# A change to a kernel

A Trainium2 kernel in raw Bass. Each change is traced through the code before it is run; then its result is given, and at the end why.

## The inputs

From the reference program:

~~~python
kernel_name = 'mk_rec_standalone_d1_rec_r8_b0fd76'
_drawn_inputs = setup_inputs
def setup_inputs(seed: int=0):
    np.random.seed(seed)
    _w = jnp.asarray
    def _rec_inputs():
        import jax
        import jax.numpy as jnp
        _rk = jax.random.key(seed)
        r_x = -0.000104943 + 0.999951 * jax.random.normal(jax.random.fold_in(_rk, 1), (512, 64, 768), jnp.float32)
        r_D = jax.random.randint(jax.random.fold_in(_rk, 2), (512,), 0, 4, jnp.int32)
        return (r_x, r_D)
    r_x, r_D = _rec_inputs()
    def _L0_rec_setup():
        import jax, jax.numpy as jnp
        import numpy as np
        B, L, DM, H, E, HD = (512, 64, 768, 4, 8, 384)
        EPS = 1e-05
        key = jax.random.key(seed)
        ks = jax.random.split(key, 10)
        s = lambda k, sh: jax.random.normal(k, sh, jnp.float32) * 0.02
        return dict(x=jax.random.normal(ks[0], (B, L, DM), jnp.float32), D=jax.random.randint(ks[1], (B,), 0, H), aw=s(ks[2], (DM,)), gW1=s(ks[3], (H, DM, HD)), gb1=jnp.zeros((H, HD), jnp.float32), gW2=s(ks[4], (H, HD, E)), gb2=jnp.zeros((H, E), jnp.float32), eW1=s(ks[5], (E, DM, DM)), eb1=jnp.zeros((E, DM), jnp.float32), bn1_g=jnp.ones((E, DM), jnp.float32), bn1_b=jnp.zeros((E, DM), jnp.float32), eW2=s(ks[6], (E, DM, HD)), eb2=jnp.zeros((E, HD), jnp.float32), bn2_g=jnp.ones((E, HD), jnp.float32), bn2_b=jnp.zeros((E, HD), jnp.float32), hW=s(ks[7], (H, HD, 2)), hb=jnp.zeros((H, 2), jnp.float32))
    _L0_rec_all = _L0_rec_setup()
    _L0_rec_in = {k: v for k, v in _L0_rec_all.items() if k in ('aw', 'gW1', 'gb1', 'gW2', 'gb2', 'eW1', 'eb1', 'bn1_g', 'bn1_b', 'eW2', 'eb2', 'bn2_g', 'bn2_b', 'hW', 'hb')}
    del _L0_rec_all
    return {'r_x': r_x, 'r_D': r_D, 'L0_rec_aw': _L0_rec_in['aw'], 'L0_rec_gW1': _L0_rec_in['gW1'], 'L0_rec_gb1': _L0_rec_in['gb1'], 'L0_rec_gW2': _L0_rec_in['gW2'], 'L0_rec_gb2': _L0_rec_in['gb2'], 'L0_rec_eW1': _L0_rec_in['eW1'], 'L0_rec_eb1': _L0_rec_in['eb1'], 'L0_rec_bn1_g': _L0_rec_in['bn1_g'], 'L0_rec_bn1_b': _L0_rec_in['bn1_b'], 'L0_rec_eW2': _L0_rec_in['eW2'], 'L0_rec_eb2': _L0_rec_in['eb2'], 'L0_rec_bn2_g': _L0_rec_in['bn2_g'], 'L0_rec_bn2_b': _L0_rec_in['bn2_b'], 'L0_rec_hW': _L0_rec_in['hW'], 'L0_rec_hb': _L0_rec_in['hb']}
def setup_inputs(seed=0):
    import zlib
    import numpy as np
    out = dict(_drawn_inputs(seed))
    spreads = {'L0_rec_gb1': (0.0, 0.8),
     'L0_rec_gb2': (0.0, 2.0),
     'L0_rec_eb1': (0.0, 0.8),
     'L0_rec_bn1_g': (1.0, 0.6),
     'L0_rec_bn1_b': (0.0, 0.8),
     'L0_rec_eb2': (0.0, 2.0),
     'L0_rec_bn2_g': (1.0, 0.6),
     'L0_rec_bn2_b': (0.0, 2.0),
     'L0_rec_hb': (0.0, 2.0)}
    factors = {'r_x': 8.0,
     'L0_rec_aw': 8.0,
     'L0_rec_gW1': 8.0,
     'L0_rec_gW2': 8.0,
     'L0_rec_eW1': 8.0,
     'L0_rec_eW2': 8.0,
     'L0_rec_hW': 2.767}
    for name, (base, spread) in spreads.items():
        noise = np.random.default_rng([zlib.crc32(name.encode()), seed]).standard_normal(out[name].shape)
        drawn = base * np.exp(spread * noise) if base else spread * noise
        out[name] = jnp.asarray(drawn.astype(out[name].dtype))
    for name, factor in factors.items():
        out[name] = (out[name] * factor).astype(out[name].dtype)
    return out
~~~

## The kernel

This version passes the check below. Parts that the changes do not touch are left out, as marked.

~~~python
from contextlib import ExitStack
import concourse.bass as bass
from concourse import mybir
F32 = mybir.dt.float32
F32R = mybir.dt.float32r
BF16 = mybir.dt.bfloat16
I32 = mybir.dt.int32
ALU = mybir.AluOpType
ACT = mybir.ActivationFunctionType
AX = mybir.AxisListType
P = 128
EPS = 1e-05
BN_SCALE = float((1.0 + EPS) ** -0.5)
CHUNK = 256
CG = 4
ROUND_TILES = 8
RING_ROUNDS = 4
BLOCK_ROUNDS = 8
RAW = 4
SPLIT = 3
AHEAD = 2
KU = 3
MT = 3
UNIT_COLS = MT * P
WIN = 30
LOW = 32
ZB = 4
IN_FLIGHT = 4
NATIVE = 3
THIRDS = 3
def rec_kernel(nc, x, D, aw, gW1, gb1, gW2, gb2, eW1, eb1, bn1_g, bn1_b, eW2, eb2, bn2_g, bn2_b, hW, hb, out):
    B, L, DM = x.shape
    H, _, HD = gW1.shape
    E = eW1.shape[0]
    KT = DM // P
    HT = HD // P
    NCH = B // CHUNK
    CB = CHUNK // P
    NBLK = B // P
    ROUNDS = NBLK * BLOCK_ROUNDS
# ... lines 41 to 45 left out
    with ExitStack() as ctx:
        def sb(name, shape, dt=F32):
            return ctx.enter_context(nc.sbuf_tensor(name, shape, dt))
        def psum(name, shape):
            return ctx.enter_context(nc.psum_tensor(name, shape, F32))
        def sem(name):
            return ctx.enter_context(nc.semaphore(name))
        PANELS = []
# ... lines 54 to 61 left out
        UNITS = [(c, kind, q, half) for c, kind, q in PANELS for half in range(2)]
        SLOTS = len(UNITS)
        PANEL_AT = {p: n for n, p in enumerate(PANELS)}
        def is_native(c, q):
            return c == 0 and q < NATIVE
        def panel_of(c, kind, q):
            return PANEL_AT[(c, kind, q)]
        def unit_of(c, kind, q, half):
            return 2 * PANEL_AT[(c, kind, q)] + half
        def is_split(u):
            c, kind, q, _ = UNITS[u]
            return kind != "c" or not is_native(c, q)
        SPLITS = []
        for u in range(SLOTS):
            SPLITS.append((SPLITS[-1] if SPLITS else 0) + is_split(u))
        SPLIT_UNITS = [u for u in range(SLOTS) if is_split(u)]
        def raw_slot(u):
            return (SPLITS[u] - 1) % RAW
        def split_slot(u):
            return (SPLITS[u] - 1) % SPLIT
        def tiles(panel, m):
            return MT * panel + m + 1
        SPLIT_EXPERTS = [(c, q) for c in range(NCH) for q in range(E) if not is_native(c, q)]
        SPLIT_EXPERT_AT = {e: n for n, e in enumerate(SPLIT_EXPERTS)}
        def h1_count(c, q, panel):
            return 2 * SPLIT_EXPERT_AT[(c, q)] + panel + 1
        def before_expert(c, q):
            if q:
                return c, q - 1
            return (c - 1, E - 1) if c else None
        def h1_slot(c, q, panel):
            at = unit_of(c, "ab"[panel], q, 1) + 2
            if panel == 0 and q and not is_native(c, q - 1):
                at = max(at, unit_of(c, "c", q - 1, 0) + 2)
            return min(at, unit_of(c, "c", q, panel) - 1)
# ... lines 97 to 100 left out
        ADD_SLOT = {unit_of(c, "c", q, 1) + 2: (c, q) for c in range(NCH) for q in range(E) if (c, q) != (NCH - 1, E - 1)}
        PICK_SLOT = {unit_of(c, "c", q, 0): (c, q) for c in range(NCH) for q in range(E)}
        def gate_at(c):
            return unit_of(c, "g", 0, 0)
        GATE_LOGITS, GATE_COPY, GATE_PICK, GATE_NORM, GATE_SET = (
            {gate_at(c) + n: c for c in range(NCH)} for n in (2 * H, 2 * H + 1, 2 * H + 2, 2 * H + 3, 2 * H + 4))
        HEAD_SLOT = gate_at(1) + 2 * H + 4
        FIRST_ROUNDS = CB * BLOCK_ROUNDS
        SLOT_THIRD = THIRDS * FIRST_ROUNDS + 1
        def to_score(third):
            return range(3 * third, min(3 * third + 3, ROUND_TILES))
        BLOCK_SLOT = {THIRDS * (BLOCK_ROUNDS * (b + 1) + 1) - SLOT_THIRD: b for b in range(CB, NBLK)}
# ... lines 113 to 134 left out
        with nc.sbuf_tensor("w2raw", [P, 2, KU, UNIT_COLS], F32) as w2raw:
# ... lines 136 to 142 left out
        gb2_bc = sb("gb2_bc", [P, H, E])
        hb_bc = sb("hb_bc", [P, H, 2])
# ... lines 145 to 165 left out
        gW2_rows, hW_rows = w2_flat[:, 0:P * E], w2_flat[:, P * E:P * (E + 2)]
        D_i, D_f = (w2_flat[0:NBLK, P * (E + n):P * (E + n + 1)] for n in (2, 3))
        hid_b = w2raw[:, :, :, :].rearrange("p a k n -> p (a k n)")[:, 0:KT * CHUNK].rearrange("p (t n) -> p t n", t=KT)
        prm = h1[:, 0, 0:2 * P].rearrange("p (a n) -> p a n", a=2)
        prm_rows = h2[:, 0, 0:2 * P].rearrange("p (a n) -> p a n", a=2)
        glogit = rows[:, 0:CHUNK]
        gsel = rows[:, CHUNK:CHUNK + CB * H * E].rearrange("p (b h e) -> p b h e", b=CB, h=H)
        feat_ps = psum("feat_ps", [P, 2, 512])
        z_ps = psum("z_ps", [P, ZB, 512])
# ... lines 175 to 180 left out
        prm_loaded = sem("prm_loaded")
# ... lines 182 to 187 left out
        zeroed = sem("zeroed")
# ... lines 189 to 192 left out
        params_ready = sem("params_ready")
        scored = sem("scored")
        summed = sem("summed")
        pen_ready = sem("pen_ready")
# ... lines 197 to 207 left out
        feat_turned = sem("feat_turned")
        feat_hi_ready = sem("feat_hi_ready")
        feat_ready = sem("feat_ready")
        hi_ready = sem("hi_ready")
        lo_ready = sem("lo_ready")
# ... lines 213 to 238 left out
        def x_count(r):
            return 16 * (r // RING_ROUNDS + 1)
        def wait_unit_used(eng, u):
            if u % 2 == 0:
                eng.wait_ge(half_used, u // 2 + 1)
            else:
                eng.wait_ge(z_ready, tiles(u // 2, MT - 1))
        def wait_loaded(eng, u):
            _, _, q, half = UNITS[u]
            if is_split(u):
                eng.wait_ge(w_loaded[raw_slot(u)], 16 * ((SPLITS[u] - 1) // RAW + 1))
            else:
                eng.wait_ge(w2_loaded[half], 16 * (q + 1))
        N1, N2 = E * KT, E * HT
        GW2_AT = 2 * P
        HW_AT = GW2_AT + H * HT * E
        D_AT = HW_AT + H * HT * 2
        PRM_LOADS = 12
        def hidden(head, m):
            return (h1, hid_b)[head // 2][:, HT * (head % 2) + m, :]
        def turned_feat(b, g):
            return (z_ps if b < CB else feat_ps)[:, g, 0:KU * P]
        block = ctx.enter_context(nc.Block())
        @block.sync
        def _(sp):
            def load_round(r):
                if r == FIRST_ROUNDS:
                    for u in range(AHEAD):
                        sp.wait_ge(w_loaded[u], 16)
                if r >= RING_ROUNDS:
                    sp.wait_ge(feat_added, r + 1 - RING_ROUNDS)
                for j in range(CG):
                    rr, jj = divmod(r * CG + j - IN_FLIGHT, CG)
                    if rr >= 0:
                        sp.wait_ge(x_loaded[rr % RING_ROUNDS][jj], x_count(rr))
                    b, rb = divmod(r, BLOCK_ROUNDS)
                    sp.dma_start(xring[:, r % RING_ROUNDS, j, :, :],
                                 x_v[b, rb, :, j, :, :]).then_inc(x_loaded[r % RING_ROUNDS][j], 16)
            for r in range(RING_ROUNDS):
                load_round(r)
            sp.wait_ge(zeroed, 1)
            for a, at, src in ((0, 0, eb1), (0, N1, bn1_g), (0, 2 * N1, eb2), (1, 0, bn1_b), (1, N1, bn2_g),
                               (1, N1 + N2, bn2_b), (1, N1 + 2 * N2, gb1)):
                src = src.rearrange("e (m p) -> (e m) p", p=P)
                sp.dma_start(prm_rows[at:at + src.shape[0], a, :], src).then_inc(prm_loaded, 16)
            sp.dma_start(D_i.bitcast(I32), D.rearrange("(b p) -> b p", p=P)).then_inc(prm_loaded, 16)
            sp.dma_start(gW2_rows, gW2.rearrange("h (m p) e -> (h m) (p e)", p=P)).then_inc(prm_loaded, 16)
            sp.dma_start(hW_rows, hW.rearrange("h (m p) c -> (h m) (p c)", p=P)).then_inc(prm_loaded, 16)
            sp.dma_start(gb2_bc[:, :, :], gb2.partition_broadcast(P)).then_inc(prm_loaded, 16)
            sp.dma_start(hb_bc[:, :, :], hb.partition_broadcast(P)).then_inc(prm_loaded, 16)
            for r in range(RING_ROUNDS, ROUNDS):
                load_round(r)
            sp.wait_ge(out_ready, NCH)
            sp.dma_start(out.rearrange("(b p) c -> p b c", p=P), out_sb[:, :, :]).then_inc(stored, 16)
            sp.wait_ge(stored, 16)
        @block.gpsimd
        def _(pool):
            nc.gpsimd.memset(ident[:, :], 0.0).then_inc(ident_zero, 1)
            pool.wait_ge(ident_zero, 1)
            nc.gpsimd.affine_select(out=ident[:, :], in_=ident[:, :], compare_op=ALU.not_equal, fill=1.0,
                                    base=0, pattern=[[-1, P]], channel_multiplier=1).then_inc(ident_ready, 1)
            for u in range(SLOTS):
                c, kind, q, half = UNITS[u]
                if u in (0, 2):
                    r = FIRST_ROUNDS - 1
                    pool.wait_ge(x_loaded[r % RING_ROUNDS][CG - 2 if u == 0 else CG - 1], x_count(r))
                ks = slice(KU * half, KU * half + KU)
                if kind == "g":
                    src = gW1_v[q, :, ks, :]
                elif kind == "c":
                    src = eW2_v[q, :, ks, :]
                else:
                    cols = UNIT_COLS * (kind == "b")
                    src = eW1_v[q, :, ks, cols:cols + UNIT_COLS]
                if is_split(u):
                    if SPLITS[u] > RAW:
                        pool.wait_ge(lo_ready, SPLITS[u] - RAW)
                    pool.dma_start(wraw[:, raw_slot(u), :, :], src).then_inc(w_loaded[raw_slot(u)], 16)
                else:
                    if q == 0:
                        pool.wait_ge(logits_ready, 1)
                    else:
                        wait_unit_used(pool, unit_of(c, "c", q - 1, half))
                    pool.dma_start(w2raw[:, half, :, :], src).then_inc(w2_loaded[half], 16)
        @block.scalar
        def _(act):
            act.dma_start(aw_bc[:, :], aw.partition_broadcast(P)).then_inc(aw_loaded, 16)
            def split_hi(u):
                if u >= SLOTS or not is_split(u):
                    return
                wait_loaded(act, u)
                if SPLITS[u] > SPLIT:
                    wait_unit_used(act, SPLIT_UNITS[SPLITS[u] - 1 - SPLIT])
                nc.scalar.activation(whi[:, split_slot(u), :, :], wraw[:, raw_slot(u), :, :],
                                     ACT.Copy).then_inc(hi_ready, 1)
            def sum_rows(r, ts):
                for t in ts:
                    j, i = divmod(t, 2)
                    if i == 0:
                        act.wait_ge(x_loaded[r % RING_ROUNDS][j], x_count(r))
                    at = r * ROUND_TILES + t
                    if at >= 2:
                        act.wait_ge(summed, at - 1)
                    if t == 0 and r >= 2:
                        act.wait_ge(mask_ready, r - 1)
                    nc.scalar.activation(copy_out[:, t % 2, :], xring[:, r % RING_ROUNDS, j, i, :], ACT.Copy,
                                         accum_out=rowsum[:, r % 2, t:t + 1]).then_inc(summed, 1)
            def softmax_exp(r):
                act.wait_ge(max_ready, r + 1)
                for h in range(2):
                    last = nc.scalar.activation(prob[0:ROUND_TILES, h, :], soft_ps[0:ROUND_TILES, L * h:L * h + L], ACT.Exp,
                                                bias=neg_max[:, r % 2, h:h + 1], accum_out=expsum[:, h:h + 1])
                last.then_inc(exp_ready, 1)
            def place_probs(r):
                act.wait_ge(prob_turned, r + 1)
                if r:
                    act.wait_ge(feat_added, r)
                for h in range(2):
                    p = slice(L * h, L * h + L)
                    last = nc.scalar.activation(pwin[p, :, WIN + h], soft_ps[p, P:P + ROUND_TILES], ACT.Copy)
                last.then_inc(pwin_ready, 1)
            def copy_rows(b):
                act.wait_ge(feat_added, (b + 1) * BLOCK_ROUNDS)
                nc.scalar.activation(rows[:, 0:DM // 2], feat_ps[:, 0, 0:DM // 2], ACT.Copy).then_inc(rows_a, 1)
            def features_hi(b, g):
                act.wait_ge(feat_turned, 2 * b + g + 1)
                c, j = divmod(b, CB)
                nc.scalar.activation(feat_hi[:, c, KU * g:KU * g + KU, P * j:P * j + P],
                                     turned_feat(b, g).rearrange("p (k n) -> p k n", k=KU),
                                     ACT.Copy).then_inc(feat_hi_ready, 1)
            def read_tile(panel, m, dest, col, scaled):
                act.wait_ge(z_ready, tiles(panel, m))
                src = z_ps[:, (MT * panel + m) % ZB, 0:CHUNK]
                if scaled:
                    ins = nc.scalar.activation(dest, src, ACT.Relu, bias=bias[:, col:col + 1], scale=scale[:, col:col + 1])
                else:
                    ins = nc.scalar.activation(dest, src, ACT.Relu, bias=bias[:, col:col + 1])
                ins.then_inc(z_read, 1)
            def read_h1(c, q, half, ms):
                panel = panel_of(c, "ab"[half], q)
                before = before_expert(c, q)
                if ms[0] == 0 and (q == 0 or before is not None):
                    if q == 0:
                        act.wait_ge(logits_ready, c + 1)
                    elif is_native(*before):
                        wait_unit_used(act, unit_of(before[0], "c", before[1], half))
                    else:
                        act.wait_ge(h1_ready, h1_count(*before, half))
                for m in ms:
                    t = MT * half + m
                    read_tile(panel, m, h1[:, t, :], KT * q + t, True)
            def read_h2(c, q, ms):
                if ms[0] == 0:
                    if q:
                        act.wait_ge(rep_added, E * c + q)
                    elif c:
                        act.wait_ge(rep_added, E * c)
                    else:
                        act.wait_ge(params_ready, 1)
                for m in ms:
                    read_tile(panel_of(c, "c", q), m, h2[:, m, :], N1 + HT * q + m, True)
            def read_gate(c, head, ms):
                if ms[0] == 0 and head % 2 == 0:
                    if not c:
                        act.wait_ge(params_ready, 1)
                    elif head == 0:
                        act.wait_ge(h1_ready, h1_count(c - 1, E - 1, 1))
                    else:
                        wait_unit_used(act, unit_of(c - 1, "c", E - 1, 1))
                for m in ms:
                    read_tile(panel_of(c, "g", head), m, hidden(head, m), N1 + N2 + HT * head + m, False)
            def read_panel(u, ms):
                c, kind, q, half = UNITS[u]
                if half == 0:
                    return
                if kind == "g":
                    read_gate(c, q, ms)
                elif kind == "c":
                    read_h2(c, q, ms)
                else:
                    read_h1(c, q, "ab".index(kind), ms)
            def gate_exp(c):
                act.wait_ge(gmax_ready, c + 1)
                for b in range(CB):
                    last = nc.scalar.activation(gexp[:, b, :], gl[:, b, :], ACT.Exp, bias=gmax[:, b:b + 1],
                                                accum_out=gsum[:, b:b + 1])
                last.then_inc(gexp_ready, 1)
            def head_exp(c):
                act.wait_ge(omax_ready, c + 1)
                for b in range(CB):
                    last = nc.scalar.activation(oexp[:, b, :], ol[:, b, :], ACT.Exp, bias=omax[:, b:b + 1],
                                                accum_out=osum[:, b:b + 1])
                last.then_inc(oexp_ready, 1)
            for r in range(FIRST_ROUNDS):
                sum_rows(r, range(0, 4))
                if r:
                    softmax_exp(r - 1)
                sum_rows(r, range(4, 5))
                if r == BLOCK_ROUNDS + 1:
                    copy_rows(0)
                sum_rows(r, range(5, 7))
                if r:
                    place_probs(r - 1)
                sum_rows(r, range(7, ROUND_TILES))
                if r == BLOCK_ROUNDS + 1:
                    for g in range(2):
                        features_hi(0, g)
            softmax_exp(FIRST_ROUNDS - 1)
            split_hi(0)
            place_probs(FIRST_ROUNDS - 1)
            split_hi(1)
            sum_rows(FIRST_ROUNDS, to_score(0))
            copy_rows(1)
            for g in range(2):
                features_hi(1, g)
            for s in range(SLOTS):
                r, third = divmod(SLOT_THIRD + s, THIRDS)
                if s - 1 in BLOCK_SLOT:
                    copy_rows(BLOCK_SLOT[s - 1])
                if r <= ROUNDS:
                    split_hi(s + AHEAD)
                if s:
                    read_panel(s - 1, (2,))
                if r > ROUNDS:
                    split_hi(s + AHEAD)
                if s - 2 in BLOCK_SLOT:
                    for g in range(2):
                        features_hi(BLOCK_SLOT[s - 2], g)
                if s in GATE_NORM:
                    gate_exp(GATE_NORM[s])
                ts = to_score(third) if r < ROUNDS else ()
                sum_rows(r, ts[:1])
                if third == 0 and FIRST_ROUNDS <= r - 2 < ROUNDS:
                    place_probs(r - 2)
                sum_rows(r, ts[1:2])
                if third == 1 and FIRST_ROUNDS < r <= ROUNDS:
                    softmax_exp(r - 1)
                sum_rows(r, ts[2:])
                read_panel(s, (0, 1))
                if s == HEAD_SLOT + 1:
# ... lines 479 to 482 left out
        def _(dve):
            links = [0]
            def link(ins):
                links[0] += 1
                ins.then_inc(link_dve, 1)
                dve.wait_ge(link_dve, links[0])
            nc.vector.memset(h2[:, :, :], 0.0).then_inc(zeroed, 1)
            nc.vector.memset(pwin[:, :, :], 0.0)
            nc.vector.memset(prob[:, :, :], 0.0)
# ... lines 492 to 496 left out
            def split_lo(u):
                if u >= SLOTS or not is_split(u):
                    return
                dve.wait_ge(hi_ready, SPLITS[u])
                nc.vector.tensor_tensor(wlo[:, split_slot(u), :, :], wraw[:, raw_slot(u), :, :],
                                        whi[:, split_slot(u), :, :].bitcast(F32), ALU.subtract).then_inc(lo_ready, 1)
            def score_tiles(r, ts):
                for t in ts:
                    j, i = divmod(t, 2)
                    if i == 0:
                        dve.wait_ge(x_loaded[r % RING_ROUNDS][j], x_count(r))
                    at = r * ROUND_TILES + t
                    if at >= 2:
                        dve.wait_ge(scored, at - 1)
                    nc.vector.tensor_tensor_reduce(
                        out=prod_out[:, t % 2, :], in0=xring[:, r % RING_ROUNDS, j, i, :], in1=aw_bc[:, :], scale=1.0,
                        scalar=0.0, op0=ALU.mult, op1=ALU.add, accum_out=score[:, r % 2, t:t + 1]).then_inc(scored, 1)
            def mask_scores(r):
                dve.wait_ge(summed, (r + 1) * ROUND_TILES)
                nc.vector.tensor_scalar(penalty[:, :], rowsum[:, r % 2, :], 0.0, -3e38, ALU.is_equal,
                                        ALU.mult).then_inc(pen_ready, 1)
                dve.wait_ge(pen_ready, r + 1)
                dve.wait_ge(scored, (r + 1) * ROUND_TILES)
                nc.vector.scalar_tensor_tensor(out=masked[:, r % 2, :], in0=penalty[:, :], scalar=3.0,
                                               in1=score[:, r % 2, :], op0=ALU.mult, op1=ALU.add).then_inc(mask_ready, 1)
            def softmax_max(r):
                dve.wait_ge(scores_turned, r + 1)
                nc.vector.tensor_reduce(neg_max[:, r % 2, :],
                                        soft_ps[0:ROUND_TILES, 0:P].rearrange("t (h l) -> t h l", h=2),
                                        AX.X, ALU.max, negate=True).then_inc(max_ready, 1)
            def softmax_norm(r):
                dve.wait_ge(exp_ready, r + 1)
                nc.vector.reciprocal(recip[:, :], expsum[:, :]).then_inc(recip_ready, 1)
                dve.wait_ge(recip_ready, r + 1)
                nc.vector.tensor_tensor(prob[0:ROUND_TILES, :, :], prob[0:ROUND_TILES, :, :],
                                        recip[:, :].unsqueeze(2).to_broadcast([ROUND_TILES, 2, L]),
                                        ALU.mult).then_inc(prob_ready, 1)
            def copy_rows(b):
                dve.wait_ge(feat_added, (b + 1) * BLOCK_ROUNDS)
                nc.vector.tensor_copy(rows[:, DM // 2:DM], feat_ps[:, 1, 0:DM // 2]).then_inc(rows_b, 1)
            def features_lo(b, g):
                dve.wait_ge(feat_hi_ready, 2 * b + g + 1)
                c, j = divmod(b, CB)
                ks = slice(KU * g, KU * g + KU)
                nc.vector.tensor_tensor(feat_lo[:, c, ks, P * j:P * j + P],
                                        turned_feat(b, g).rearrange("p (k n) -> p k n", k=KU),
                                        feat_hi[:, c, ks, P * j:P * j + P].bitcast(F32),
                                        ALU.subtract).then_inc(feat_ready, 1)
            def split_h1(c, q, half):
                n = SPLIT_EXPERT_AT[(c, q)]
# ... lines 547 to 561 left out
            def pick_gate(c, q):
                n = E * c + q
                if n:
                    dve.wait_ge(gate_bc_ready, n)
                nc.vector.tensor_copy(pick[:, :], sel[:, q:q + 1].to_broadcast([P, P])).then_inc(pick_ready, 1)
# ... lines 567 to 579 left out
            def add_last():
                c, q = NCH - 1, E - 1
                dve.wait_ge(gate_bc_ready, E * NCH)
                for m in range(HT):
                    dve.wait_ge(z_read, tiles(panel_of(c, "c", q), m))
                    nc.vector.tensor_tensor(h2[:, m, :], h2[:, m, :], gate_bc, ALU.mult).then_inc(last_gated, 1)
                    dve.wait_ge(last_gated, m + 1)
                    if m == 0:
                        dve.wait_ge(rep_added, E * NCH - 1)
                    nc.vector.tensor_tensor(rep[:, m, :], rep[:, m, :], h2[:, m, :], ALU.add).then_inc(last_added, 1)
            def head_pick(c):
                dve.wait_ge(out_logits, c + 1)
                for b in range(CB):
                    last = nc.vector.tensor_tensor(osel[:, b, :, :], out_ps[b].rearrange("p (h c) -> p h c", c=2),
                                                   hb_bc[:, :, :], ALU.add)
                link(last)
                link(nc.vector.tensor_tensor(osel[:, :, :, :], osel[:, :, :, :],
                                             head_is[:, CB * c:CB * c + CB, :].unsqueeze(3).to_broadcast([P, CB, H, 2]),
                                             ALU.mult))
                link(nc.vector.tensor_reduce(ol[:, :, :], osel[:, :, :, :].rearrange("p b h c -> p b c h"), AX.X, ALU.add))
                nc.vector.tensor_reduce(omax[:, :], ol[:, :, :], AX.X, ALU.max, negate=True).then_inc(omax_ready, 1)
            def head_norm(c):
                dve.wait_ge(oexp_ready, c + 1)
                link(nc.vector.reciprocal(orec[:, :], osum[:, :]))
                nc.vector.tensor_tensor(out_sb[:, CB * c:CB * c + CB, :], oexp[:, :, :],
                                        orec[:, :].unsqueeze(2).to_broadcast([P, CB, 2]),
                                        ALU.mult).then_inc(out_ready, 1)
            def gate_copy(c):
                dve.wait_ge(logits_ready, c + 1)
                for h in range(H):
                    rows_h = slice(32 * h, 32 * h + E)
                    last = nc.vector.tensor_copy(glogit[rows_h, :], logit_ps[rows_h, :])
                last.then_inc(gl_ready, 1)
            def gate_pick(c):
                dve.wait_ge(gl_turned, c + 1)
                for b in range(CB):
                    turned_b = turn_ps[:, P * b:P * b + P].rearrange("p (h e) -> p h e", h=H)
                    link(nc.vector.tensor_tensor(gsel[:, b, :, :], turned_b[:, :, 0:E], gb2_bc[:, :, :], ALU.add))
                    link(nc.vector.tensor_tensor(gsel[:, b, :, :], gsel[:, b, :, :],
                                                 head_is[:, CB * c + b, :].unsqueeze(2).to_broadcast([P, H, E]),
                                                 ALU.mult))
                    link(nc.vector.tensor_reduce(gl[:, b, :], gsel[:, b, :, :].rearrange("p h e -> p e h"),
                                                 AX.X, ALU.add))
                nc.vector.tensor_reduce(gmax[:, :], gl[:, :, :], AX.X, ALU.max, negate=True).then_inc(gmax_ready, 1)
            def gate_norm(c):
                dve.wait_ge(gexp_ready, c + 1)
                link(nc.vector.reciprocal(grec[:, :], gsum[:, :]))
                nc.vector.tensor_tensor(gate[:, :, :], gexp[:, :, :],
                                        grec[:, :].unsqueeze(2).to_broadcast([P, CB, E]),
                                        ALU.mult).then_inc(gate_ready, 1)
            def gate_set(c):
                dve.wait_ge(gate_turned, c + 1)
                if c:
                    dve.wait_ge(gate_bc_ready, E * c)
                nc.vector.tensor_copy(gateT[0:E, :], turn_ps[0:E, 0:CHUNK]).then_inc(gateT_hi_ready, 1)
                dve.wait_ge(gateT_hi_ready, c + 1)
                nc.vector.tensor_tensor(gateT[LOW:LOW + E, :], turn_ps[0:E, 0:CHUNK], gateT[0:E, :].bitcast(F32),
                                        ALU.subtract).then_inc(gateT_ready, 1)
            def set_params():
                dve.wait_ge(prm_turned, 1)
                nc.vector.tensor_copy(gW2_sb[:, :, :],
                                      turn_ps[:, GW2_AT:HW_AT].rearrange("p (e r) -> p r e", e=E))
                nc.vector.tensor_copy(hW_sb[:, :, :], turn_ps[:, HW_AT:D_AT].rearrange("p (c r) -> p r c", c=2))
                for h in range(H):
                    nc.vector.tensor_scalar(head_is[:, :, h], turn_ps[:, D_AT:D_AT + NBLK], float(h), None,
                                            ALU.is_equal)
                nc.vector.tensor_copy(prm[:, 0, 0:2 * N1 + N2], turn_ps[:, 0:2 * N1 + N2])
                nc.vector.tensor_copy(prm[:, 1, 0:N1 + 2 * N2 + H * HT],
                                      turn_ps[:, P:P + N1 + 2 * N2 + H * HT]).then_inc(prm_read, 1)
                dve.wait_ge(prm_read, 1)
                nc.vector.tensor_scalar(scale[:, 0:N1], prm[:, 0, N1:2 * N1], BN_SCALE, None, ALU.mult)
                link(nc.vector.tensor_scalar(scale[:, N1:N1 + N2], prm[:, 1, N1:N1 + N2], BN_SCALE, None, ALU.mult))
                nc.vector.tensor_tensor(bias[:, 0:N1], prm[:, 0, 0:N1], scale[:, 0:N1], ALU.mult)
                link(nc.vector.tensor_tensor(bias[:, N1:N1 + N2], prm[:, 0, 2 * N1:2 * N1 + N2], scale[:, N1:N1 + N2],
                                             ALU.mult))
                nc.vector.tensor_tensor(bias[:, 0:N1], bias[:, 0:N1], prm[:, 1, 0:N1], ALU.add)
                nc.vector.tensor_tensor(bias[:, N1:N1 + N2], bias[:, N1:N1 + N2],
                                        prm[:, 1, N1 + N2:N1 + 2 * N2], ALU.add)
                nc.vector.tensor_copy(bias[:, N1 + N2:N1 + N2 + H * HT],
                                      prm[:, 1, N1 + 2 * N2:N1 + 2 * N2 + H * HT]).then_inc(params_ready, 1)
            dve.wait_ge(aw_loaded, 16)
            for r in range(FIRST_ROUNDS):
                score_tiles(r, range(0, 1))
                if r:
                    mask_scores(r - 1)
                score_tiles(r, range(1, 3))
                if r:
                    softmax_max(r - 1)
                if r == BLOCK_ROUNDS + 2:
                    for g in range(2):
                        features_lo(0, g)
                score_tiles(r, range(3, 5))
                if r:
                    softmax_norm(r - 1)
                if r == BLOCK_ROUNDS + 1:
                    copy_rows(0)
                score_tiles(r, range(5, ROUND_TILES))
                if r == BLOCK_ROUNDS + 2:
                    dve.wait_ge(prm_loaded, 16 * PRM_LOADS)
                    nc.vector.tensor_copy(D_f, D_i.bitcast(I32)).then_inc(D_ready, 1)
            mask_scores(FIRST_ROUNDS - 1)
            set_params()
            softmax_max(FIRST_ROUNDS - 1)
            softmax_norm(FIRST_ROUNDS - 1)
            split_lo(0)
            split_lo(1)
            score_tiles(FIRST_ROUNDS, to_score(0))
            copy_rows(1)
            for g in range(2):
                features_lo(1, g)
            for s in range(SLOTS):
                r, third = divmod(SLOT_THIRD + s, THIRDS)
                if s in GATE_COPY:
                    gate_copy(GATE_COPY[s])
                if s in GATE_PICK:
                    gate_pick(GATE_PICK[s])
                if s - 1 in BLOCK_SLOT:
                    copy_rows(BLOCK_SLOT[s - 1])
                ts = to_score(third) if r < ROUNDS else ()
                score_tiles(r, ts[:1])
                if third == 0 and r <= ROUNDS:
                    mask_scores(r - 1)
                if third == 1 and FIRST_ROUNDS < r <= ROUNDS:
                    softmax_max(r - 1)
                if third == 2 and FIRST_ROUNDS < r <= ROUNDS:
                    softmax_norm(r - 1)
                split_lo(s + AHEAD)
                for c, q, half in H1_SLOT.get(s, ()):
                    split_h1(c, q, half)
                score_tiles(r, ts[1:])
                if s - 2 in BLOCK_SLOT:
                    for g in range(2):
# ... lines 712 to 729 left out
        def _(pe):
            def products(psum_tile, w_hi, w_lo, a_hi, a_lo, first, last):
                nc.tensor.matmul(psum_tile, w_hi, a_hi, start=first, stop=False)
                nc.tensor.matmul(psum_tile, w_hi, a_lo, start=False, stop=False)
                return nc.tensor.matmul(psum_tile, w_lo, a_hi, start=False, stop=last)
            def unit(u):
                c, kind, q, half = UNITS[u]
                panel = u // 2
                if is_split(u):
                    pe.wait_ge(lo_ready, SPLITS[u])
                    if kind == "c":
                        pe.wait_ge(h1_ready, h1_count(c, q, half))
                        a_hi, a_lo = h1_hi, h1_lo
                    else:
                        a_hi, a_lo = feat_hi[:, c, :, :], feat_lo[:, c, :, :]
                    slot = split_slot(u)
                else:
                    wait_loaded(pe, u)
                for m in range(MT):
                    z = z_ps[:, (MT * panel + m) % ZB, 0:CHUNK]
                    cols = slice(P * m, P * m + P)
                    if half == 0 and tiles(panel, m) > ZB:
                        pe.wait_ge(z_read, tiles(panel, m) - ZB)
                    for k in range(KU):
                        kk = KU * half + k
                        if is_split(u):
                            last = products(z, whi[:, slot, k, cols], wlo[:, slot, k, cols], a_hi[:, kk, :],
                                            a_lo[:, kk, :], kk == 0, kk == KT - 1)
                        else:
                            if m == 0:
                                pe.wait_ge(z_read, tiles(panel_of(c, "ab"[half], q), k))
                            last = nc.tensor.matmul(z, w2raw[:, half, k, cols], h1[:, kk, :], start=(kk == 0),
                                                    stop=(kk == KT - 1))
                    if half == 1:
                        last.then_inc(z_ready, 1)
                if half == 0:
                    last.then_inc(half_used, 1)
            def turn_scores(r):
                pe.wait_ge(mask_ready, r + 1)
                nc.tensor.transpose(soft_ps[0:ROUND_TILES, 0:P], masked[:, r % 2, :], ident[:, :]).then_inc(scores_turned, 1)
            def turn_probs(r):
                pe.wait_ge(prob_ready, r + 1)
                nc.tensor.transpose(soft_ps[:, P:2 * P], prob[:, :, :].rearrange("t h l -> t (h l)"),
                                    ident[:, :]).then_inc(prob_turned, 1)
            def add_features(r, between=None):
                pe.wait_ge(pwin_ready, r + 1)
                b, in_block = divmod(r, BLOCK_ROUNDS)
                if b and in_block == 0:
                    pe.wait_ge(rows_a, b)
                    pe.wait_ge(rows_b, b)
                    if b > CB:
                        pe.wait_ge(feat_ready, 2 * b)
                for i in range(2):
                    if i and between is not None:
                        turn_scores(between)
                    at = WIN - (4 * in_block + 2 * i)
                    for half in range(2):
                        for j in range(CG):
                            last = nc.tensor.matmul(feat_ps[32 * j:32 * j + 32, half, 0:DM // 2],
                                                    pwin[:, 2 * j + i, at:at + 32],
                                                    xring[:, r % RING_ROUNDS, j, i, DM // 2 * half:DM // 2 * (half + 1)],
                                                    start=(in_block == 0 and i == 0),
                                                    stop=(in_block == BLOCK_ROUNDS - 1 and i == 1),
                                                    tile_position=(0, 32 * j))
                last.then_inc(feat_added, 1)
            def turn_features(b):
                pe.wait_ge(rows_a, b + 1)
                pe.wait_ge(rows_b, b + 1)
                for g in range(2):
                    for k in range(KU):
                        last = nc.tensor.transpose(turned_feat(b, g)[:, P * k:P * k + P], rows[:, KU * g + k:DM:KT],
                                                   ident[:, :])
                    last.then_inc(feat_turned, 1)
            def gate_broadcast(c, q):
                n = E * c + q
                pe.wait_ge(pick_ready, n + 1)
                pe.wait_ge(gateT_ready, c + 1)
                if n:
                    pe.wait_ge(gated_ready, n)
                nc.tensor.matmul(gate_bc, pick[:, :], gateT[:, :], start=True, stop=True).then_inc(gate_bc_ready, 1)
            def gate_logits(c):
                pe.wait_ge(z_read, tiles(panel_of(c, "g", H - 1), MT - 1))
                if c:
                    pe.wait_ge(gated_ready, E * c)
                for m in range(HT):
                    for head in range(H):
                        last = nc.tensor.matmul(logit_ps[32 * head:32 * head + E, :], gW2_sb[:, HT * head + m, :],
                                                hidden(head, m), start=(m == 0), stop=(m == HT - 1),
                                                tile_position=(0, 32 * head))
                last.then_inc(logits_ready, 1)
            def head_logits(c):
                pe.wait_ge(feat_ready, 2 * NBLK)
                if c == 0:
                    pe.wait_ge(rep_added, E)
                for m in range(HT):
                    if c:
                        pe.wait_ge(last_added, m + 1)
                    for b in range(CB):
                        last = nc.tensor.matmul(out_ps[b], rep[:, m, P * b:P * b + P], hW_m[:, m, :, :],
                                                start=(m == 0), stop=(m == HT - 1))
                last.then_inc(out_logits, 1)
            def turn_gate_logits(c):
                pe.wait_ge(gl_ready, c + 1)
                for b in range(CB):
                    last = nc.tensor.transpose(turn_ps[:, P * b:P * b + P], glogit[:, P * b:P * b + P], ident[:, :])
                last.then_inc(gl_turned, 1)
            def turn_gate(c):
                pe.wait_ge(gate_ready, c + 1)
                for b in range(CB):
                    last = nc.tensor.transpose(turn_ps[0:E, P * b:P * b + P], gate[:, b, :], ident[:, :])
                last.then_inc(gate_turned, 1)
            def turn_params():
                pe.wait_ge(prm_loaded, 16 * PRM_LOADS)
                pe.wait_ge(D_ready, 1)
                for a, n in ((0, 2 * N1 + N2), (1, N1 + 2 * N2 + H * HT)):
                    nc.tensor.transpose(turn_ps[:, P * a:P * a + n], prm_rows[0:n, a, :], ident[0:n, 0:n])
                n = H * HT
                for src, cols, at in ((gW2_rows, E, GW2_AT), (hW_rows, 2, HW_AT)):
                    for e in range(cols):
                        nc.tensor.transpose(turn_ps[:, at + n * e:at + n * e + n], src[:, e::cols], ident[0:n, 0:n])
                last = nc.tensor.transpose(turn_ps[:, D_AT:D_AT + NBLK], D_f, ident[0:NBLK, 0:NBLK])
                last.then_inc(prm_turned, 1)
            pe.wait_ge(ident_ready, 1)
            turn_scores(0)
            for r in range(FIRST_ROUNDS):
                turn_probs(r)
                if r == BLOCK_ROUNDS:
                    turn_features(0)
                add_features(r, r + 1 if r + 1 < FIRST_ROUNDS else None)
                if r == BLOCK_ROUNDS + 2:
                    turn_params()
            turn_features(1)
            for s in range(SLOTS):
                r, third = divmod(SLOT_THIRD + s, THIRDS)
                if s in (gate_at(c) for c in range(NCH)):
                    pe.wait_ge(feat_ready, 2 * CB * (UNITS[s][0] + 1))
                unit(s)
                if s in GATE_LOGITS:
                    gate_logits(GATE_LOGITS[s])
                if s in GATE_COPY:
                    turn_gate_logits(GATE_COPY[s])
                if s in GATE_NORM:
                    turn_gate(GATE_NORM[s])
                if s == HEAD_SLOT:
                    head_logits(0)
                if s - 1 in PICK_SLOT:
                    gate_broadcast(*PICK_SLOT[s - 1])
                if third == 0 and FIRST_ROUNDS <= r - 2 < ROUNDS:
                    add_features(r - 2)
                if third == 0 and r <= ROUNDS:
                    turn_scores(r - 1)
                if third == 2 and FIRST_ROUNDS < r <= ROUNDS:
                    turn_probs(r - 1)
                if s - 1 in BLOCK_SLOT:
                    turn_features(BLOCK_SLOT[s - 1])
            head_logits(1)
_INS = ["r_x", "r_D"] + ["L0_rec_" + n for n in ("aw", "gW1", "gb1", "gW2", "gb2", "eW1", "eb1", "bn1_g", "bn1_b",
                                                 "eW2", "eb2", "bn2_g", "bn2_b", "hW", "hb")]
_OUTS = [((512, 2), "float32")]
def kernel(**inputs):
# ... lines 890 to 895 left out
    for name in _INS:
        a = _np.ascontiguousarray(inputs[name])
        arrays[f"in_{name}_dram"] = a
        args.append(nc.dram_tensor(f"in_{name}_dram", a.shape, _mybir.dt.from_np(a.dtype), kind="ExternalInput").ap())
    for i, (shape, dtype) in enumerate(_OUTS):
        dt = _mybir.dt.from_np(_np.dtype(dtype))
        args.append(nc.dram_tensor(f"out_{i}_dram", shape, dt, kind="ExternalOutput").ap())
    rec_kernel(nc, *args)
    r = _run(nc, [arrays], core_ids=[0])
    return r.results[0]["out_0_dram"]
~~~

## The check

Each version is built for the chip and then run in the instruction-level simulator with its race detector on. The run must end, and the outputs must be finite and agree with the reference within bounds. A version can fail by a data race, a semaphore race, a deadlock, NaN or inf, wrong values, a read of memory that it has not written, or a refusal by the build. The simulator fills memory that was never written with NaN and refuses most reads of bytes that still belong to an earlier tile.

## Change 1, to the kernel above

~~~diff
--- before.py
+++ after.py
@@ -257,7 +257,7 @@
         def hidden(head, m):
             return (h1, hid_b)[head // 2][:, HT * (head % 2) + m, :]
         def turned_feat(b, g):
-            return (z_ps if b < CB else feat_ps)[:, g, 0:KU * P]
+            return z_ps[:, ZB - 2 + g, 0:KU * P] if b < CB else feat_ps[:, g, 0:KU * P]
         block = ctx.enter_context(nc.Block())
         @block.sync
         def _(sp):
@@ -274,19 +274,7 @@
                     b, rb = divmod(r, BLOCK_ROUNDS)
                     sp.dma_start(xring[:, r % RING_ROUNDS, j, :, :],
                                  x_v[b, rb, :, j, :, :]).then_inc(x_loaded[r % RING_ROUNDS][j], 16)
-            for r in range(RING_ROUNDS):
-                load_round(r)
-            sp.wait_ge(zeroed, 1)
-            for a, at, src in ((0, 0, eb1), (0, N1, bn1_g), (0, 2 * N1, eb2), (1, 0, bn1_b), (1, N1, bn2_g),
-                               (1, N1 + N2, bn2_b), (1, N1 + 2 * N2, gb1)):
-                src = src.rearrange("e (m p) -> (e m) p", p=P)
-                sp.dma_start(prm_rows[at:at + src.shape[0], a, :], src).then_inc(prm_loaded, 16)
-            sp.dma_start(D_i.bitcast(I32), D.rearrange("(b p) -> b p", p=P)).then_inc(prm_loaded, 16)
-            sp.dma_start(gW2_rows, gW2.rearrange("h (m p) e -> (h m) (p e)", p=P)).then_inc(prm_loaded, 16)
-            sp.dma_start(hW_rows, hW.rearrange("h (m p) c -> (h m) (p c)", p=P)).then_inc(prm_loaded, 16)
-            sp.dma_start(gb2_bc[:, :, :], gb2.partition_broadcast(P)).then_inc(prm_loaded, 16)
-            sp.dma_start(hb_bc[:, :, :], hb.partition_broadcast(P)).then_inc(prm_loaded, 16)
-            for r in range(RING_ROUNDS, ROUNDS):
+            for r in range(ROUNDS):
                 load_round(r)
             sp.wait_ge(out_ready, NCH)
             sp.dma_start(out.rearrange("(b p) c -> p b c", p=P), out_sb[:, :, :]).then_inc(stored, 16)
@@ -297,6 +285,17 @@
             pool.wait_ge(ident_zero, 1)
             nc.gpsimd.affine_select(out=ident[:, :], in_=ident[:, :], compare_op=ALU.not_equal, fill=1.0,
                                     base=0, pattern=[[-1, P]], channel_multiplier=1).then_inc(ident_ready, 1)
+            pool.wait_ge(zeroed, 1)
+            pool.wait_ge(scored, 2)
+            for a, at, src in ((0, 0, eb1), (0, N1, bn1_g), (0, 2 * N1, eb2), (1, 0, bn1_b), (1, N1, bn2_g),
+                               (1, N1 + N2, bn2_b), (1, N1 + 2 * N2, gb1)):
+                src = src.rearrange("e (m p) -> (e m) p", p=P)
+                pool.dma_start(prm_rows[at:at + src.shape[0], a, :], src).then_inc(prm_loaded, 16)
+            pool.dma_start(D_i.bitcast(I32), D.rearrange("(b p) -> b p", p=P)).then_inc(prm_loaded, 16)
+            pool.dma_start(gW2_rows, gW2.rearrange("h (m p) e -> (h m) (p e)", p=P)).then_inc(prm_loaded, 16)
+            pool.dma_start(hW_rows, hW.rearrange("h (m p) c -> (h m) (p c)", p=P)).then_inc(prm_loaded, 16)
+            pool.dma_start(gb2_bc[:, :, :], gb2.partition_broadcast(P)).then_inc(prm_loaded, 16)
+            pool.dma_start(hb_bc[:, :, :], hb.partition_broadcast(P)).then_inc(prm_loaded, 16)
             for u in range(SLOTS):
                 c, kind, q, half = UNITS[u]
                 if u in (0, 2):
@@ -447,10 +446,11 @@
             split_hi(0)
             place_probs(FIRST_ROUNDS - 1)
             split_hi(1)
-            sum_rows(FIRST_ROUNDS, to_score(0))
             copy_rows(1)
+            sum_rows(FIRST_ROUNDS, to_score(0)[:1])
             for g in range(2):
                 features_hi(1, g)
+            sum_rows(FIRST_ROUNDS, to_score(0)[1:])
             for s in range(SLOTS):
                 r, third = divmod(SLOT_THIRD + s, THIRDS)
                 if s - 1 in BLOCK_SLOT:
@@ -635,7 +635,7 @@
                 dve.wait_ge(gateT_hi_ready, c + 1)
                 nc.vector.tensor_tensor(gateT[LOW:LOW + E, :], turn_ps[0:E, 0:CHUNK], gateT[0:E, :].bitcast(F32),
                                         ALU.subtract).then_inc(gateT_ready, 1)
-            def set_params():
+            def copy_head_params():
                 dve.wait_ge(prm_turned, 1)
                 nc.vector.tensor_copy(gW2_sb[:, :, :],
                                       turn_ps[:, GW2_AT:HW_AT].rearrange("p (e r) -> p r e", e=E))
@@ -643,6 +643,7 @@
                 for h in range(H):
                     nc.vector.tensor_scalar(head_is[:, :, h], turn_ps[:, D_AT:D_AT + NBLK], float(h), None,
                                             ALU.is_equal)
+            def set_params():
                 nc.vector.tensor_copy(prm[:, 0, 0:2 * N1 + N2], turn_ps[:, 0:2 * N1 + N2])
                 nc.vector.tensor_copy(prm[:, 1, 0:N1 + 2 * N2 + H * HT],
                                       turn_ps[:, P:P + N1 + 2 * N2 + H * HT]).then_inc(prm_read, 1)
@@ -678,15 +679,17 @@
                     dve.wait_ge(prm_loaded, 16 * PRM_LOADS)
                     nc.vector.tensor_copy(D_f, D_i.bitcast(I32)).then_inc(D_ready, 1)
             mask_scores(FIRST_ROUNDS - 1)
+            softmax_max(FIRST_ROUNDS - 1)
+            copy_head_params()
+            softmax_norm(FIRST_ROUNDS - 1)
             set_params()
-            softmax_max(FIRST_ROUNDS - 1)
-            softmax_norm(FIRST_ROUNDS - 1)
             split_lo(0)
             split_lo(1)
-            score_tiles(FIRST_ROUNDS, to_score(0))
             copy_rows(1)
+            score_tiles(FIRST_ROUNDS, to_score(0)[:1])
             for g in range(2):
                 features_lo(1, g)
+            score_tiles(FIRST_ROUNDS, to_score(0)[1:])
             for s in range(SLOTS):
                 r, third = divmod(SLOT_THIRD + s, THIRDS)
                 if s in GATE_COPY:
@@ -771,7 +774,7 @@
                 pe.wait_ge(prob_ready, r + 1)
                 nc.tensor.transpose(soft_ps[:, P:2 * P], prob[:, :, :].rearrange("t h l -> t (h l)"),
                                     ident[:, :]).then_inc(prob_turned, 1)
-            def add_features(r, between=None):
+            def add_features(r, between=None, turn_at=(1, 0)):
                 pe.wait_ge(pwin_ready, r + 1)
                 b, in_block = divmod(r, BLOCK_ROUNDS)
                 if b and in_block == 0:
@@ -780,10 +783,10 @@
                     if b > CB:
                         pe.wait_ge(feat_ready, 2 * b)
                 for i in range(2):
-                    if i and between is not None:
-                        turn_scores(between)
                     at = WIN - (4 * in_block + 2 * i)
                     for half in range(2):
+                        if between is not None and (i, half) == turn_at:
+                            turn_scores(between)
                         for j in range(CG):
                             last = nc.tensor.matmul(feat_ps[32 * j:32 * j + 32, half, 0:DM // 2],
                                                     pwin[:, 2 * j + i, at:at + 32],
@@ -855,14 +858,15 @@
                 turn_probs(r)
                 if r == BLOCK_ROUNDS:
                     turn_features(0)
-                add_features(r, r + 1 if r + 1 < FIRST_ROUNDS else None)
+                add_features(r, r + 1 if r + 1 < FIRST_ROUNDS else None, (0, 1) if r + 2 == FIRST_ROUNDS else (1, 0))
                 if r == BLOCK_ROUNDS + 2:
                     turn_params()
             turn_features(1)
             for s in range(SLOTS):
                 r, third = divmod(SLOT_THIRD + s, THIRDS)
-                if s in (gate_at(c) for c in range(NCH)):
-                    pe.wait_ge(feat_ready, 2 * CB * (UNITS[s][0] + 1))
+                for c in range(NCH):
+                    if s - gate_at(c) in (0, 1):
+                        pe.wait_ge(feat_ready, 2 * CB * (c + 1) - 1 + s - gate_at(c))
                 unit(s)
                 if s in GATE_LOGITS:
                     gate_logits(GATE_LOGITS[s])
~~~

### Trace

1. Hunks, in order.
   - `turned_feat`: for b < CB the turned features move from z_ps banks 0 and 1 to banks 2 and 3.
   - sync: the 12 parameter DMAs leave the SP queue.
   - gpsimd: the same 12 DMAs, after `zeroed >= 1` and `scored >= 2`.
   - scalar: `copy_rows(1)` comes first, and round 16's tiles are split around `features_hi(1, g)`.
   - `copy_head_params` is cut out of `set_params`.
   - vector: `softmax_max(15)` and `softmax_norm(15)` move ahead of `set_params`; tiles are reordered as on scalar.
   - `add_features`: `turn_at`, which for r=14 is (0,1).
   - tensor: the `feat_ready` wait is split over two slots.

2. Banks. CB=2 and ZB=4, so `ZB - 2 + g` gives 2 and 3. Columns 0:384 fit the 512 of a bank. Panel p, tile m uses bank (3p+m)%4, so panel 0 writes banks 0, 1, 2 and panel 1 writes 3, 0, 1. Does unit 0 now overwrite features still being read? Slot 0 waits for 2*2*1-1+0 = 3. `features_lo` increments `feat_ready` in the order (0,0), (0,1), (1,0), (1,1), so 3 means that DVE has read bank 2 for b=1. The ACT read of it precedes, through `feat_hi_ready >= 3`. Bank 3 may still be read by (1,1), but unit 0 touches only banks 0, 1 and 2. Slot 1 waits for 4, and bank 3 is first written in unit 2. This assumes that the gate panels come first in the left-out PANELS; the old wait at `gate_at(0)` rested on the same thing, as the first use of z_ps.

3. Operands of unit 0. Half 0 uses kk = 0..2, which is `ks` of g=0. Both b=0 and b=1 of g=0 are complete at 3. Half 1 uses kk = 3..5, needing (1,1), which is count 4. ACT may write feat_hi k 3..5 while PE reads k 0..2; these are different bytes. For c=1 the waits are 7 and 8: 7 covers b=2 wholly and (3,0), 8 covers (3,1). The two halves of a panel are adjacent slots, by `for half in range(2)`. The sets match what each half reads.

4. Reuse of banks 2 and 3 from b=0 to b=1. `turn_features(1)` waits `rows_a >= 2` and `rows_b >= 2`. On ACT, `features_hi(0, g)` at r=9 is ahead of `copy_rows(1)`; on DVE `features_lo(0, g)` at r=10 is ahead too. ScalarE and VectorE queues are strict FIFO, per the Trainium skill's PSUM page, and the waited increment belongs to a later instruction of the same engine, so the reads precede the transposes. Between g=0 and g=1 the reader is in bank 2 while PE writes bank 3, which are different banks.

5. Parameter DMAs on the pool queue. Destinations are prm_rows in h2, D_i, gW2_rows and hW_rows in w2_flat, gb2_bc and hb_bc. The h2 memset is ordered by `zeroed`. The removed block also sat behind SP's x_loaded waits of rounds 0 to 3; those waits concern only ring loads, and no DVE or ACT write was ordered by them. The new waits order more of DVE's opening memsets, not fewer. Where w2_flat lives is in left-out lines; its bytes are the same as before. Are the DMAs legal on gpsimd? They did no cast on SP, since HWDGE cannot cast, and plain copies are allowed on both paths.

6. Their semaphore. All twelve increments of 16 go to prm_loaded, and both waiters ask for 16*12, the full total, so no partial sum can satisfy the wait. `pool.wait_ge(scored, 2)` is met by DVE's first two tiles, which need aw_loaded and x_loaded. `scored` only rises.

7. Could the pool queue form a cycle? zeroed and scored 2 come from DVE without needing parameters. DVE waits for prm_loaded at the end of r=10; Pool has issued all twelve before its wait for u=0, `x_loaded[3][2] >= 64`. SP's round 15 needs `feat_added >= 12`, which depends on rounds 0 to 11. PE's `turn_params` after round 10 waits D_ready and prm_loaded, both available. Round 16 on SP waits w_loaded[0] and [1], which Pool feeds after x_loaded of round 15. No edge returns.

8. r=14 in PE: `(0,1)` places `turn_scores(15)` after four matmuls. It waits mask_ready 16, from `mask_scores(15)`, which needs scored and summed of 128. ACT's round 15 contains `softmax_exp(14)` and `place_probs(14)`; the latter waits prob_turned 15 (issued before `add_features(14)`) and feat_added 14. Neither needs feat_added 15. The transpose writes soft_ps columns 0:128; exp(14) had read them before prob_ready 15, which PE waited on, and `pwin_ready >= 15` closes the probability reads. The feat_ps accumulation lies in other banks, and at in_block 6 no start flag is set. For every other r the default (1,0), tested at half 0, reproduces the old place.

9. DVE order. `softmax_max(15)` waits scores_turned 16, supplied in step 8 from `mask_scores(15)`, which is ahead. `copy_head_params` waits prm_turned, incremented after round 10. `softmax_norm(15)` waits exp_ready 16, from ACT `softmax_exp(15)`, the first thing after its loop. `set_params` has no wait of its own on turn_ps now, but follows `dve.wait_ge(prm_turned, 1)` in the same queue. turn_ps is next written in `gate_logits`, through `logit_ps`, after z_read, whose ACT reads wait params_ready, which is later in DVE. The RAW on prm still has prm_read.

10. New overlap: DVE reads turn_ps while ACT runs exp(15) on soft_ps. Do they share a bank? The PSUM declarations are left out. In the passing version PE's `turn_params` after round 10 writes turn_ps while DVE and ACT may read soft_ps for round 11, with nothing ordering them; a shared bank would have been flagged there. So the banks are distinct, and `set_params` beside `turn_probs(15)` is covered by the same fact.

11. Consumers of the moved parameters. gW2_sb is read in `gate_logits` after z_read, whose ACT reads wait params_ready; that increment comes later in DVE than the gW2_sb copy. hW_sb and head_is are read later still. `read_gate(0, ...)` overwrites h1 and hid_b only after params_ready, hence after prm and the w2_flat rows are consumed.

12. Tail order on ACT and DVE. ACT: place_probs(15), split_hi(1), copy_rows(1) on feat_added 16. PE reaches that from pwin_ready 16 alone. DVE: split_lo(0), split_lo(1), copy_rows(1), tile (16,0). `to_score(0)` is range(0,3), so the slices give t=0 and then t=1,2, with all three run once and in order. The counts `at - 1` are unchanged, and t=2 still waits for x_loaded[0][1]. ACT's t=0 needs mask_ready 15, long set. Round 16 on SP needs feat_added 13 and the two weight loads, so tile 0 arrives. features_hi(1,0) waits feat_turned 3, after rows_a and rows_b, both incremented before tile 0 on each engine. Nothing circular.

13. Weighing. No fault was found in the printed lines. The riskiest new access is unit 0's write of z_ps bank 2 and its read of feat_lo while the last feature piece is in progress; `pe.wait_ge(feat_ready, 2 * CB * (c + 1) - 1 + s - gate_at(c))` closes it with 3 at slot 0 and 4 at slot 1. The residual doubt lies in the left-out PSUM and SBUF layout. The forecast is that the check passes.

Verdict before the run: it passes the check (chance of passing: 90 in 100).

### Result

The version passed the check. It also gave the right result on a Trainium2 chip.

## Why change 1 passed

A near version failed with a data race:

~~~text
PsumBankConflict: PSUM bank conflict (core 0): PE WRITE(z_ps) and the earlier Activation READ(z_ps) both use PSUM bank 3, partitions 0-31, and nothing orders them: the earlier instruction is Activation instruction #202 and engine PE is only synchronized with Activation instructions through #201.
Prior Instruction I-1045 : ACT Activation wait:S[feat_turned]>=4 out=[dt.float32r@feat_hi_set+896:[[3072, 128], [256, 3], [1, 128]]] in=[dt.float32@z_ps_set+512:[[2048, 128], [1, 384]], 0, 1, 0] func=ActivationFunctionType.Copy  update:S[feat_hi_ready]++1
[cut]
~~~

From that version to this one:

~~~diff
--- before.py
+++ after.py
@@ -258,5 +258,5 @@
             return (h1, hid_b)[head // 2][:, HT * (head % 2) + m, :]
         def turned_feat(b, g):
-            return (z_ps if b < CB else feat_ps)[:, g, 0:KU * P]
+            return z_ps[:, ZB - 2 + g, 0:KU * P] if b < CB else feat_ps[:, g, 0:KU * P]
         block = ctx.enter_context(nc.Block())
         @block.sync
~~~

The likeliest break was slot 0. Change 1 lowers PE's wait there from `feat_ready` 4 to 3: `2 * CB * (c + 1) - 1 + s - gate_at(c)`. Piece (b=1, g=1) may then still be under read by ACT and DVE.

Unit 0 writes `z_ps[:, (MT * panel + m) % ZB, 0:CHUNK]` at indices 0, 1 and 2. With `z_ps[:, ZB - 2 + g, 0:KU * P]`, g=0 lies in index 2 and its last read is covered by count 3. Piece g=1 lies in index 3, first written in unit 2, after slot 1 has waited for 4. This takes the gate panels as coming first; `PANELS` is left out.

The near version kept `(z_ps if b < CB else feat_ps)[:, g, 0:KU * P]`, which puts g=1 in index 1. Its message shows this: the read starts at `z_ps_set+512` with row 2048, the output is `feat_hi_set+896` = 3·256 + 128 (k=3, second block of 128), and the wait is `S[feat_turned]>=4`. Unit 0's m=1 tile writes index 1, likely the unnamed PE write. The message's "PSUM bank 3" is physical.

The kernel before the change used index 1 too, but waited for 4. The rule comes from the message and from the Trainium skill's PSUM page: two engines on one bank and quadrant must be ordered, different columns or not.

The trace in hindsight. Step 2 decided it: it places the turned pieces in indices 2 and 3, unit 0 in 0, 1 and 2, and pairs counts 3 and 4 with slots 0 and 1. Step 3 adds that the operands of each half match those counts. 

Step 2 rests on the left-out `PANELS`. Steps 8 and 10 rest on left-out PSUM declarations, step 10 by inference from the earlier pass, and step 5 on the unseen place of `w2_flat`. The simulator pass settles these doubts for the checker: no conflict or cycle arose from the moved DMAs, the earlier `turn_scores(15)` or the reordered DVE work. The chip run gave the right result, which agrees but proves no ordering.

To carry over. When a wait is relaxed so that a matmul starts before the last piece of a PSUM staging area has been read, list the banks that the matmul writes and check that each piece not covered by the lower count lies in another bank until the full wait.
